# A change to a kernel

A Trainium2 kernel in raw Bass. Each change is traced through the code before it is run; then its result is given, and at the end why.

## The inputs

From the reference program:

~~~python
kernel_name = 'mk_adaln_ffn_d1_seqx_r4_ea4fd5'
_drawn_inputs = setup_inputs
def setup_inputs(seed: int=0):
    np.random.seed(seed)
    _w = jnp.asarray
    def _rec_inputs():
        import jax
        import jax.numpy as jnp
        _rk = jax.random.key(seed)
        x = -0.000125 + 0.9999 * jax.random.normal(jax.random.fold_in(_rk, 1), (32, 64, 1024), jnp.float32)
        _lenS = 64 - jax.random.randint(jax.random.fold_in(_rk, 7), (32,), 0, max(1, 64 // 4) + 1, jnp.int32)
        _lenS2 = 64 - jax.random.randint(jax.random.fold_in(_rk, 8), (32,), 0, max(1, 64 // 4) + 1, jnp.int32)
        itok_B_0_7 = jax.random.randint(jax.random.fold_in(_rk, 11), (32,), 0, 8, jnp.int32)
        return (x, itok_B_0_7)
    x, itok_B_0_7 = _rec_inputs()
    def _L0_cond_setup():
        import jax, jax.numpy as jnp
        import numpy as np
        TOP_K = 2
        LANG_BIAS = 5.0
        SCALING = 32.0 / 16.0
        LANGUAGE_PAD_ID = -1
        key = jax.random.key(seed)
        ks = jax.random.split(key, 6)
        B, T, D, O, E, R = (4, 512, 1024, 1024, 8, 16)
        x = jax.random.normal(ks[0], (B, T, D), dtype=jnp.float32)
        language_ids = jax.random.randint(ks[1], (B,), 0, E).astype(jnp.int64)
        W = jax.random.normal(ks[2], (O, D), dtype=jnp.float32) * (1.0 / np.sqrt(D))
        Wr = jax.random.normal(ks[3], (E, D), dtype=jnp.float32) * (1.0 / np.sqrt(D))
        A = jax.random.normal(ks[4], (E, R, D), dtype=jnp.float32) * (1.0 / np.sqrt(D))
        Bm = jax.random.normal(ks[5], (O, R), dtype=jnp.float32) * 0.0
        Bm = jnp.broadcast_to(Bm, (E, O, R)) + jax.random.normal(ks[5], (E, O, R), dtype=jnp.float32) * 0.02
        return {'x': x, 'language_ids': language_ids, 'W': W, 'Wr': Wr, 'A': A, 'B': Bm}
    _L0_cond_all = _L0_cond_setup()
    _L0_cond_in = {k: v for k, v in _L0_cond_all.items() if k in ('W', 'Wr', 'A', 'B')}
    del _L0_cond_all
    def _L0_ffn_setup():
        import jax, jax.numpy as jnp
        import numpy as np
        OUT, IN, RANK = (1024, 1024, 256)
        B, T = (4, 1024)
        key = jax.random.key(seed)
        kx, ku, ks, kv = jax.random.split(key, 4)
        x = jax.random.normal(kx, (B, T, IN), dtype=jnp.float32)
        U = jax.random.normal(ku, (OUT, RANK), dtype=jnp.float32) / np.sqrt(OUT)
        S = jax.random.uniform(ks, (RANK,), dtype=jnp.float32, minval=0.1, maxval=10.0)
        S = jnp.sort(S)[::-1]
        V = jax.random.normal(kv, (IN, RANK), dtype=jnp.float32) / np.sqrt(IN)
        return {'x': x, 'U': U, 'S': S, 'V': V}
    _L0_ffn_all = _L0_ffn_setup()
    _L0_ffn_in = {k: v for k, v in _L0_ffn_all.items() if k in ('U', 'S', 'V')}
    del _L0_ffn_all
    return {'x': x, 'itok_B_0_7': itok_B_0_7, 'L0_cond_W': _L0_cond_in['W'], 'L0_cond_Wr': _L0_cond_in['Wr'], 'L0_cond_A': _L0_cond_in['A'], 'L0_cond_B': _L0_cond_in['B'], 'L0_ffn_U': _L0_ffn_in['U'], 'L0_ffn_S': _L0_ffn_in['S'], 'L0_ffn_V': _L0_ffn_in['V']}
def setup_inputs(seed=0):
    import zlib
    import numpy as np
    out = dict(_drawn_inputs(seed))
    spreads = {}
    factors = {'L0_cond_Wr': 4.052}
    for name, (base, spread) in spreads.items():
        noise = np.random.default_rng([zlib.crc32(name.encode()), seed]).standard_normal(out[name].shape)
        drawn = base * np.exp(spread * noise) if base else spread * noise
        out[name] = jnp.asarray(drawn.astype(out[name].dtype))
    for name, factor in factors.items():
        out[name] = (out[name] * factor).astype(out[name].dtype)
    return out
~~~

## The kernel

This version passes the check below. Parts that the changes do not touch are left out, as marked.

~~~python
from contextlib import ExitStack
import concourse.bass as bass
from concourse import mybir
F32 = mybir.dt.float32
F32R = mybir.dt.float32r
I32 = mybir.dt.int32
U32 = mybir.dt.uint32
ALU = mybir.AluOpType
ACT = mybir.ActivationFunctionType
LANG_BIAS = 5.0
SCALING = 32.0 / 16.0
def adaln_ffn(nc, xt, x, ids, VW, W, AW, B, U, S, out):
    P = 128
    TILES, _, DC, _ = xt.shape
    D = DC * P
    E = 8
    ER = AW.shape[2] - E
    R = ER // E
    OC, _, HQ = W.shape
    O = OC * P
    RANK = U.shape[1] * P
    MC = RANK // P
    BANK = 512
    HALF = D // BANK
    CPB = BANK // P
    LOG = ER
    Z0 = ER + E
    COLS = ER + E + RANK
    TCOLS = ER + E + P
    MH = HQ // P
    WRING = 4
    XTR = 4
    XR = 6
    GATE_STEPS = 7
    FINS = 4
# ... lines 36 to 38 left out
    with ExitStack() as ctx:
        def sb(name, shape, dt):
            return ctx.enter_context(nc.sbuf_tensor(name, shape, dt))
        def bank(name):
            return ctx.enter_context(nc.psum_tensor(name, [P, BANK], F32))
        def sem(name):
            return ctx.enter_context(nc.semaphore(name))
# ... lines 46 to 85 left out
        zh = w_hi[:, :, :].rearrange("p c n -> p (c n)")[:, 0:2 * 7 * P].rearrange("p (q j n) -> p q j n", q=2, j=7)
        zl = w_lo[:, :, :].rearrange("p c n -> p (c n)")[:, 0:2 * 7 * P].rearrange("p (q j n) -> p q j n", q=2, j=7)
        w_flat = w_raw[:, :, :].rearrange("p c n -> p (c n)")
        b_raw = w_flat[:, 0:OC * ER].rearrange("p (c n) -> p c n", c=OC)
        zs = w_flat[:, 0:8 * P].rearrange("p (j n) -> p j n", n=P)
        blk = w_flat[:, 8 * P:16 * P].rearrange("p (q m n) -> p q m n", q=2, m=4)
        tr = w_flat[:, 16 * P:24 * P].rearrange("p (q m n) -> p q m n", q=2, m=4)
        u_raw = w_flat[:, OC * ER:OC * ER + MC * O].rearrange("p (m o) -> p m o", m=MC)
        y = vw_raw[:, :, :].rearrange("p c n -> p (c n)")[:, 0:MC * O].rearrange("p (m o) -> p m o", m=MC)
        tsum = vw_raw[:, :, :].rearrange("p c n -> p (c n)")[:, MC * O:2 * MC * O].rearrange("p (j n) -> p j n", n=BANK)
        ups = vw_raw[:, :, :].rearrange("p c n -> p (c n)")[:, 2 * MC * O:2 * MC * O + 3 * BANK].rearrange(
            "p (j n) -> p j n", n=BANK)
        th = v_hi[:, :, :].rearrange("p c n -> p (c n)").rearrange("p (j n) -> p j n", n=BANK)
# ... lines 99 to 104 left out
        zt_bank = [zt, gt]
        zt_v = [b[:, :].rearrange("p (m t n) -> p m t n", m=MC, t=2) for b in zt_bank]
        vw_load = [sem(f"vw_load{k}") for k in range(OC)]
        vw_rest_load = sem("vw_rest_load")
# ... lines 109 to 113 left out
        ids_load = sem("ids_load")
        xt_load = [sem(f"xt_load{j}") for j in range(XTR)]
        x_load = [sem(f"x_load{j}") for j in range(XR)]
        stored = [sem(f"stored{j}") for j in range(XR)]
# ... lines 118 to 139 left out
        xt_lo = sem("xt_lo")
        pj_done = sem("pj_done")
        xt_used = sem("xt_used")
        gate_step = sem("gate_step")
        dtop_ready = sem("dtop_ready")
        exp_done = sem("exp_done")
        gh_done = sem("gh_done")
        gt_done = sem("gt_done")
        blk_done = sem("blk_done")
        tr_load = sem("tr_load")
        tr_diag = sem("tr_diag")
        gt_hi = sem("gt_hi")
        gt_lo = sem("gt_lo")
        z_copied = sem("z_copied")
        zt_done = sem("zt_done")
        z_half_copied = sem("z_half_copied")
        zb_copied = sem("zb_copied")
        z0_done = sem("z0_done")
        sums_done = sem("sums_done")
        za_hi = sem("za_hi")
        za_lo = sem("za_lo")
        zb_hi = sem("zb_hi")
        zb_lo = sem("zb_lo")
        y_done = sem("y_done")
        tsum_done = sem("tsum_done")
# ... lines 165 to 172 left out
        LAST = TILES - 1
        PAIRS = TILES // 2
        LAG = 4
        SQ = 32
        SQS = P // SQ
        MOVES = 16 * SQS * (SQS - 1)
        PRODS = 7
        READS = 6
        ADDS = 3
        bank_a, bank_b, bank_c, bank_d = fin
        def w_chunk(i):
            return vw_raw[:, i // 2, RANK:RANK + HQ] if i % 2 == 0 else w_raw[:, i // 2, :]
        block = ctx.enter_context(nc.Block())
        @block.sync
        def _(sp):
            def load_w(k):
                sp.dma_start(w_raw[:, k, :], W[k, :, :]).then_inc(w_load[k], 16)
            def load_xt(t):
                if t >= XTR:
                    sp.wait_ge(xt_lo, t - XTR + 1)
                sp.dma_start(xt_raw[:, t % XTR, :, :], xt[t, :, :, :]).then_inc(xt_load[t % XTR], 16)
            def load_x(t):
                if t >= XR:
                    sp.wait_ge(stored[t % XR], 16 * (t // XR))
                sp.dma_start(x_all[:, t % XR, :], x_v[t, :, :]).then_inc(x_load[t % XR], 16)
            def store_pair(p):
                sp.wait_ge(fin_read, READS * p + 6)
                sp.dma_start(out_v[2 * p, :, :], x_all[:, (2 * p) % XR, :]).then_inc(stored[(2 * p) % XR], 16)
                sp.wait_ge(side_add, ADDS * p + 3)
                sp.dma_start(out_v[2 * p + 1, :, :], x_all[:, (2 * p + 1) % XR, :]).then_inc(stored[(2 * p + 1) % XR], 16)
            first = RANK + P
            sp.dma_start(vw_raw[:, 0, 0:first], VW[0, :, 0:first]).then_inc(vw_load[0], 16)
            load_w(0)
            load_w(1)
            for k in range(2, OC):
# ... lines 208 to 213 left out
                if k == 5:
                    load_xt(0)
                if k == 6:
                    sp.wait_ge(w_lo_done, 4)
                    sp.dma_start(b_raw, B).then_inc(b_load, 16)
            for t in range(1, XTR):
                load_xt(t)
            sp.dma_start(s_col[:, :], S).then_inc(s_load, 16)
            sp.wait_ge(w_lo_done, 12)
            sp.dma_start(u_raw, U).then_inc(u_load, 16)
            load_xt(XTR)
            for t in range(LAG):
                load_x(t)
            load_xt(XTR + 1)
            for t in range(LAG, XR):
                load_x(t)
            def move_blocks(p):
                sp.wait_ge(blk_done, 3 * p)
                for i in range(SQS):
                    for j in range(SQS):
                        if i != j:
                            sp.dma_start(tr[SQ * j:SQ * (j + 1), p % 2, :, SQ * i:SQ * (i + 1)],
                                         blk[SQ * i:SQ * (i + 1), p % 2, :, SQ * j:SQ * (j + 1)]).then_inc(tr_load, 16)
            for p in range(1, PAIRS):
                if 2 * p + XTR < TILES:
                    load_xt(2 * p + XTR)
                    load_xt(2 * p + 1 + XTR)
                if 2 * p >= XR:
                    load_x(2 * p)
                    load_x(2 * p + 1)
                if p < PAIRS - 1:
                    move_blocks(p)
                if p >= 2:
                    store_pair(p - 2)
            p = PAIRS - 2
            sp.wait_ge(fin_read, READS * p + 4)
            sp.dma_start(out_v[2 * p, :, 0:BANK], x_all[:, (2 * p) % XR, 0:BANK]).then_inc(stored[(2 * p) % XR], 16)
            sp.wait_ge(fin_read, READS * p + 5)
            sp.wait_ge(side_add, ADDS * p + 3)
            sp.dma_start(out_v[2 * p + 1, :, :], x_all[:, (2 * p + 1) % XR, :]).then_inc(stored[(2 * p + 1) % XR], 16)
            sp.wait_ge(fin_read, READS * p + 6)
# ... lines 255 to 260 left out
            for j in range(XR):
                n = len(range(j, TILES, XR)) + (2 if j == LAST % XR else 1 if j in ((LAST - 1) % XR, (LAST - 3) % XR) else 0)
                sp.wait_ge(stored[j], 16 * n)
        @block.gpsimd
        def _(pool):
# ... lines 266 to 272 left out
            def split_x(t):
                pool.wait_ge(xt_hi, t + 1)
                nc.gpsimd.tensor_sub(xT_lo[:, t % XTR, :, :], xt_raw[:, t % XTR, :, :],
                                     xT_hi[:, t % XTR, :, :].bitcast(F32)).then_inc(xt_lo, 1)
            def split_x_half(t, h):
                pool.wait_ge(xt_hi, t + 1)
                ks = slice(h * MH, (h + 1) * MH)
                op = nc.gpsimd.tensor_sub(xT_lo[:, t % XTR, ks, :], xt_raw[:, t % XTR, ks, :],
                                          xT_hi[:, t % XTR, ks, :].bitcast(F32))
                if h == 1:
                    op.then_inc(xt_lo, 1)
            def make_tsum(j):
                if j == 1:
                    pool.wait_ge(tsum_done, 1)
                if j == 3:
                    pool.wait_ge(tsum_done, 2)
                a, b = ((y[:, 0, BANK:], y[:, 0, 0:BANK]), (y[:, 1, BANK:], tsum[:, 0, :]),
                        (y[:, 1, BANK:], y[:, 0, BANK:]), (y[:, 1, 0:BANK], tsum[:, 1, :]))[j]
                nc.gpsimd.tensor_sub(tsum[:, j, :], a, b).then_inc(tsum_done, 1)
            def side(t, n, j):
                cols = slice(n * BANK, (n + 1) * BANK)
                pool.wait_ge(x_load[t % XR], 16 * (t // XR + 1))
                nc.gpsimd.tensor_add(x_all[:, t % XR, cols], x_all[:, t % XR, cols], ups[:, j, :]).then_inc(side_add, 1)
            def sides(p):
                pool.wait_ge(fin_read, READS * p + 1)
                side(2 * p + 1, 0, 1)
                side(2 * p, 1, 1)
                pool.wait_ge(fin_read, READS * p + 3)
                side(2 * p + 1, 1, 2)
# ... lines 302 to 306 left out
            split_x(3)
            pool.wait_ge(y_done, MC)
            make_tsum(0)
            make_tsum(1)
# ... lines 311 to 315 left out
            split_x(5)
            pool.wait_ge(us_lo_done, MC)
            split_x(6)
            split_x(7)
# ... lines 320 to 327 left out
        def _(pe):
            def triple(dst, l_hi, l_lo, r_hi, r_lo, first, last, shared=False):
                nc.tensor.matmul(dst, l_hi, r_hi, start=first, stop=False, skip_group_check=shared)
                nc.tensor.matmul(dst, l_hi, r_lo, start=False, stop=False, skip_group_check=shared)
                return nc.tensor.matmul(dst, l_lo, r_hi, start=False, stop=last, skip_group_check=shared)
            def p_dst(h, m):
                j = MH * h + m
                return fin[j // 2][:, RANK * (j % 2):RANK * (j % 2 + 1)]
# ... lines 336 to 357 left out
            def p_chunk_high_first(i):
                k, h = divmod(i, 2)
                pe.wait_ge(v_hi_done, k + 1)
                pe.wait_ge(w_hi_done, i + 1)
                for m in range(MH):
                    cols = slice(m * P, (m + 1) * P)
                    nc.tensor.matmul(p_dst(h, m), w_hi[:, i % WRING, cols], v_hi[:, k, :], start=False, stop=False,
                                     skip_group_check=True)
                pe.wait_ge(v_lo_done, k + 1)
                for m in range(MH):
                    cols = slice(m * P, (m + 1) * P)
                    nc.tensor.matmul(p_dst(h, m), w_hi[:, i % WRING, cols], v_lo[:, k, :], start=False, stop=False,
                                     skip_group_check=True)
                pe.wait_ge(w_lo_done, i + 1)
                for m in range(MH):
                    cols = slice(m * P, (m + 1) * P)
                    last = nc.tensor.matmul(p_dst(h, m), w_lo[:, i % WRING, cols], v_hi[:, k, :], start=False, stop=True,
                                            skip_group_check=True)
                last.then_inc(w_used, 1)
            def p_chunk(i):
                k, h = divmod(i, 2)
                pe.wait_ge(w_lo_done, i + 1)
                if h == 0:
                    pe.wait_ge(v_lo_done, k + 1)
                for m in range(MH):
                    cols = slice(m * P, (m + 1) * P)
                    last = triple(p_dst(h, m), w_hi[:, i % WRING, cols], w_lo[:, i % WRING, cols],
                                  v_hi[:, k, :], v_lo[:, k, :], False, True, shared=True)
                    if k == OC - 1 and m % 2 == 1:
                        last.then_inc(p_ready, 1)
                if k < OC - 1:
                    last.then_inc(w_used, 1)
            def project(t):
                q, r = t % 2, t % XTR
                pe.wait_ge(xt_lo, t + 1)
                if t >= 2:
                    pe.wait_ge(gh_done, t - 1)
                if 2 <= t < 4:
                    pe.wait_ge(z_copied, t - 1)
                for k in range(DC):
                    if t == 0 and k == 0:
                        pe.wait_ge(aw_lo, 1)
                    if t == 0 and k % 2 == 0:
                        pe.wait_ge(p_lo, k // 2 + 1)
                    last = triple(pj[q][:, 0:TCOLS], xT_hi[:, r, k, :], xT_lo[:, r, k, :],
                                  proj_hi[:, k, 0:TCOLS], proj_lo[:, k, 0:TCOLS], k == 0, k == DC - 1)
                    if t == 2 and k == MH:
                        mix(0)
                last.then_inc(pj_done, 1)
            def half_t(p):
                r = (2 * p) % XTR
                dst = zt_v[p % 2][:, 1, :, :]
                for k in range(DC):
                    last = triple(dst, proj_hi[:, k, TCOLS:COLS], proj_lo[:, k, TCOLS:COLS],
                                  xT_hi[:, r:r + 2, k, :], xT_lo[:, r:r + 2, k, :], k == 0, False, shared=True)
                    if k == MH + 1 and (p == 0 or p == PAIRS - 1):
                        pe.wait_ge(z_copied, 2 if p == 0 else 4)
                        for t in range(2):
                            nc.tensor.matmul(zt_v[p % 2][:, 0, t, :], z_sb[:, t, :], ident[:, :], start=False, stop=False,
                                             is_transpose=True, skip_group_check=True)
                last.then_inc(xt_used, 1)
            def zt_free(p):
                if p == 1:
                    pe.wait_ge(bv_lo_done, 1)
                if p == 2:
                    pe.wait_ge(za_lo, 1)
                if p >= 2:
                    pe.wait_ge(sums_done, 4 * (p - 1))
                if p >= 3:
                    pe.wait_ge(z_half_copied, p - 2)
            def transpose_gh(p):
                dst = gt if p == 0 else pj[0]
                pe.wait_ge(gh_done, 2 * p + 2)
                for t in range(2):
                    last = nc.tensor.transpose(dst[:, t * P:(t + 1) * P], gh[:, t, :], ident[:, :])
                last.then_inc(gt_done, 1)
            def mix(p):
                if p == 0:
                    pe.wait_ge(bv_lo_done, 1)
                pe.wait_ge(gt_lo, p + 1)
                for m in range(MC):
                    cols = slice(m * P, (m + 1) * P)
                    last = triple(zt_bank[p % 2][:, 2 * m * P:2 * (m + 1) * P], bv_hi[:, cols], bv_lo[:, cols],
                                  ghT_hi[:, :], ghT_lo[:, :], False, True, shared=True)
                last.then_inc(zt_done, 1)
            def product(p, dst, x, y_hi, y_lo, first, last):
                q = p % 2
                triple(dst[:, :], zh[:, q, x, :], zl[:, q, x, :], y_hi, y_lo, first, last, shared=True).then_inc(prod, 1)
            def us(m, n):
                cols = slice(n * BANK, (n + 1) * BANK)
                return us_hi[:, m, cols], us_lo[:, m, cols]
            def t_of(j):
                return th[:, j, :], tl[:, j, :]
            def free_bank(p, read_count):
                if p >= 1:
                    pe.wait_ge(fin_read, READS * (p - 1) + read_count)
            def p1(p):
                if p == 0:
                    pe.wait_ge(za_lo, 1)
                    pe.wait_ge(us_lo_done, 1)
                else:
                    pe.wait_ge(zb_lo, p + 1)
                free_bank(p, 4)
                product(p, bank_a, 0, *us(0, 0), True, False)
            def p6(p):
                if p == 0:
                    pe.wait_ge(zb_lo, 1)
                    pe.wait_ge(tl_done, 1)
                free_bank(p, 1)
                product(p, bank_b, 4, *t_of(1), True, True)
            def p7(p):
                if p == 0:
                    pe.wait_ge(tl_done, 2)
                free_bank(p, 5)
                product(p, bank_c, 5, *t_of(2), True, False)
            def p5(p):
                free_bank(p, 6)
                product(p, bank_d, 3, *t_of(0), True, False)
            def p2(p):
                if p == 0:
                    pe.wait_ge(us_lo_done, MC)
                pe.wait_ge(u_copied, p + 1)
                product(p, bank_a, 1, *us(1, 0), False, True)
            def p4(p):
                pe.wait_ge(fin_read, READS * p + 2)
                product(p, bank_c, 2, *t_of(3), False, True)
            def p3(p):
                pe.wait_ge(fin_read, READS * p + 3)
                product(p, bank_d, 6, *us(1, 1), False, True)
            def first_part(p):
                p1(p)
                p6(p)
                p7(p)
                p5(p)
                p2(p)
            def second_part(p):
                p4(p)
                p3(p)
            def expand(q, dst, x, lo, hi):
                for m in range(MC):
                    last = triple(dst[:, 0:hi - lo], zh[:, q, x + m, :], zl[:, q, x + m, :],
                                  us_hi[:, m, lo:hi], us_lo[:, m, lo:hi], m == 0, m == MC - 1)
                last.then_inc(end_prod, 1)
            def make_bv():
                pe.wait_ge(b_lo_done, 1)
                for c in range(OC):
                    last = triple(bv_ps, b_hi[:, c, :], b_lo[:, c, :], v_hi[:, c, :], v_lo[:, c, :],
                                  c == 0, c == OC - 1)
                last.then_inc(bv_done, 1)
# ... lines 507 to 518 left out
            make_bv()
            project(1)
            half_t(0)
            transpose_gh(0)
            for p in range(1, PAIRS):
                project(2 * p)
                project(2 * p + 1)
                zt_free(p)
                half_t(p)
                if p == PAIRS - 1:
                    mix(p - 1)
                if p >= 2:
                    first_part(p - 2)
                if 3 <= p < PAIRS - 1:
                    mix(p - 1)
                if p == PAIRS - 1:
                    transpose_gh(p)
                if p >= 2:
                    second_part(p - 2)
                if p == 2:
                    mix(1)
            p = PAIRS - 2
            q = (PAIRS - 1) % 2
            p1(p)
            p6(p)
            mix(PAIRS - 1)
            p7(p)
            p5(p)
            p2(p)
            second_part(p)
            pe.wait_ge(za_lo, 2)
            expand(q, bank_b, 0, 0, BANK)
            pe.wait_ge(fin_read, READS * p + 4)
            expand(q, bank_a, 0, BANK, D)
            pe.wait_ge(zb_lo, PAIRS)
            pe.wait_ge(fin_read, READS * p + 5)
            expand(q, bank_c, MC, 0, BANK)
            pe.wait_ge(fin_read, READS * p + 6)
            expand(q, bank_d, MC, BANK, BANK + BANK // 2)
            pe.wait_ge(end_read, 1)
            expand(q, bank_b, MC, BANK + BANK // 2, D)
        @block.scalar
        def _(act):
            def split_w(i):
                k, h = divmod(i, 2)
                if i == 0:
                    act.wait_ge(vw_rest_load, 16)
                    nc.scalar.copy(w_hi[:, 0, P:HQ], w_chunk(0)[:, P:HQ]).then_inc(w_hi_done, 1)
                    return
                if h == 1:
                    act.wait_ge(w_load[k], 16)
                if i >= WRING:
                    act.wait_ge(w_used, i - WRING + 1)
                nc.scalar.copy(w_hi[:, i % WRING, :], w_chunk(i)).then_inc(w_hi_done, 1)
            def split_v(k):
                act.wait_ge(vw_load[k], 16)
                nc.scalar.copy(v_hi[:, k, :], vw_raw[:, k, 0:RANK]).then_inc(v_hi_done, 1)
            def split_p(b):
                act.wait_ge(p_ready, b + 1)
                nc.scalar.copy(proj_hi[:, 2 * b:2 * b + 2, Z0:COLS],
                               fin[b][:, :].rearrange("p (c n) -> p c n", c=2)).then_inc(p_hi, 1)
            def split_x(t):
                act.wait_ge(xt_load[t % XTR], 16 * (t // XTR + 1))
                if t >= XTR:
                    act.wait_ge(xt_used, (t - XTR) // 2 + 1)
                nc.scalar.copy(xT_hi[:, t % XTR, :, :], xt_raw[:, t % XTR, :, :]).then_inc(xt_hi, 1)
            def split_us(m):
                nc.scalar.copy(us_hi[:, m, :], y[:, m, :]).then_inc(us_hi_done, 1)
            def make_y(m):
                nc.scalar.activation(y[:, m, :], u_raw[:, m, :], ACT.Copy, scale=s_col[:, m:m + 1]).then_inc(y_done, 1)
            def split_t(b):
                act.wait_ge(tsum_done, 2 * b + 2)
                nc.scalar.copy(th[:, 2 * b:2 * b + 2, :], tsum[:, 2 * b:2 * b + 2, :]).then_inc(th_done, 1)
            def zh_free(p):
                if p >= 2:
                    act.wait_ge(prod, PRODS * (p - 1))
            def split_za(p):
                act.wait_ge(zt_done, p + 1)
                zh_free(p)
                nc.scalar.copy(zh[:, p % 2, 0:MC, :], zt_v[p % 2][:, :, 0, :]).then_inc(za_hi, 1)
            def split_zb_plain(p):
                act.wait_ge(za_lo, 2)
                nc.scalar.copy(zh[:, p % 2, MC:2 * MC, :], zt_v[p % 2][:, :, 1, :]).then_inc(zb_hi, 1)
            def copy_half(p):
                act.wait_ge(zt_done, p + 1)
                act.wait_ge(zb_lo, p)
                nc.scalar.copy(zs[:, 1:3, :], zt_v[p % 2][:, 1, :, :]).then_inc(z_half_copied, 1)
            def split_zb(p):
                act.wait_ge(sums_done, 4 * p + 4)
                if p == 0:
                    nc.scalar.copy(zh[:, 0, 2:7, :], zs[:, 2:7, :]).then_inc(zb_hi, 1)
                else:
                    zh_free(p)
                    nc.scalar.copy(zh[:, p % 2, :, :], zs[:, 0:7, :]).then_inc(zb_hi, 1)
            def split_gh_moved(p):
                act.wait_ge(tr_load, MOVES * p)
                act.wait_ge(tr_diag, SQS * p)
                nc.scalar.copy(ghT_hi[:, :], tr[:, p % 2, 0:2, :]).then_inc(gt_hi, 1)
            def move_diagonal(p):
                act.wait_ge(blk_done, 3 * p)
                for i in range(SQS):
                    rows = slice(SQ * i, SQ * (i + 1))
                    nc.scalar.copy(tr[rows, p % 2, :, rows], blk[rows, p % 2, :, rows]).then_inc(tr_diag, 1)
            def copy_u(p):
                act.wait_ge(prod, PRODS * p + 1)
                if p >= 1:
                    act.wait_ge(fin_read, READS * (p - 1) + 1)
                nc.scalar.copy(ups[:, 0, :], bank_a[:, :]).then_inc(u_copied, 1)
            def split_gh(p):
                act.wait_ge(gt_done, 1 if p == 0 else 2)
                nc.scalar.copy(ghT_hi[:, :], (gt if p == 0 else pj[0])[:, 0:2 * P]).then_inc(gt_hi, 1)
            def copy_z(t):
                act.wait_ge(gate_step, GATE_STEPS * t + 1)
                nc.scalar.copy(z_sb[:, t % 2, :], pj[t % 2][:, Z0:TCOLS]).then_inc(z_copied, 1)
            def exp_top(s):
                act.wait_ge(dtop_ready, s + 1)
                nc.scalar.activation(etop[:, :], dtop[:, :], ACT.Exp, accum_out=esum[:, :]).then_inc(exp_done, 1)
            def pair(p):
                exp_top(2 * p)
                exp_top(2 * p + 1)
                if p >= 3:
                    split_gh_moved(p - 1)
                if p < PAIRS - 2:
                    split_x(2 * p + 4)
                copy_u(p - 2)
                if p == 2:
                    split_gh_moved(1)
                move_diagonal(p)
                if p < PAIRS - 2:
                    split_x(2 * p + 5)
                copy_half(p - 1)
                split_zb(p - 1)
            def last_pair(p):
                copy_z(2 * p)
                exp_top(2 * p)
                copy_z(2 * p + 1)
                exp_top(2 * p + 1)
                split_gh_moved(p - 1)
                copy_half(p - 1)
                copy_u(p - 2)
                split_zb(p - 1)
                split_gh(p)
            first = RANK + P
            act.dma_start(vw_raw[:, 0, first:], VW[0, :, first:]).then_inc(vw_rest_load, 16)
            act.dma_start(vw_raw[:, 1, :], VW[1, :, :]).then_inc(vw_load[1], 16)
            act.wait_ge(const, 3 + E)
            nc.scalar.activation(esum[:, :], iota_e[:, 0:1], ACT.Exp).then_inc(act_warm, 1)
            act.wait_ge(act_warm, 1)
            for i in range(2 * OC):
# ... lines 668 to 670 left out
                if i == OC:
                    act.wait_ge(aw_load, 16)
                    nc.scalar.copy(proj_hi[:, :, 0:Z0], aw_raw[:, :, :]).then_inc(aw_hi, 1)
                if i == OC + 2:
                    split_x(0)
                if i == OC + 4:
                    act.wait_ge(b_load, 16)
                    nc.scalar.copy(b_hi[:, :, :], b_raw).then_inc(b_hi_done, 1)
                if i == OC + 6:
                    split_x(1)
# ... lines 681 to 701 left out
            split_za(0)
            nc.scalar.copy(zs[:, 2, :], zt_v[0][:, 1, 1, :]).then_inc(zb_copied, 1)
            split_t(1)
            split_x(5)
            exp_top(2)
            split_zb(0)
            exp_top(3)
            move_diagonal(1)
# ... lines 710 to 718 left out
        def _(dve):
            def split_w(i):
                if i == 0:
                    dve.wait_ge(w_first_hi, 1)
                dve.wait_ge(w_hi_done, i + 1)
                nc.vector.tensor_sub(w_lo[:, i % WRING, :], w_chunk(i),
                                     w_hi[:, i % WRING, :].bitcast(F32)).then_inc(w_lo_done, 1)
            def split_v(k):
                dve.wait_ge(v_hi_done, k + 1)
                nc.vector.tensor_sub(v_lo[:, k, :], vw_raw[:, k, 0:RANK], v_hi[:, k, :].bitcast(F32)).then_inc(v_lo_done, 1)
            def split_p(b):
                dve.wait_ge(p_hi, b + 1)
                nc.vector.tensor_sub(proj_lo[:, 2 * b:2 * b + 2, Z0:COLS],
                                     fin[b][:, :].rearrange("p (c n) -> p c n", c=2),
                                     proj_hi[:, 2 * b:2 * b + 2, Z0:COLS].bitcast(F32)).then_inc(p_lo, 1)
            def split_us(m):
                dve.wait_ge(us_hi_done, m + 1)
                nc.vector.tensor_sub(us_lo[:, m, :], y[:, m, :], us_hi[:, m, :].bitcast(F32)).then_inc(us_lo_done, 1)
            def make_target():
                dve.wait_ge(ids_load, 16)
                dve.wait_ge(const, 3 + E)
                nc.vector.tensor_copy(ids_f[:, :], ids_i[:, :]).then_inc(setup, 1)
                dve.wait_ge(setup, 1)
                nc.vector.tensor_tensor(
                    target[:, :, :],
                    ids_f[:, :].rearrange("p (t o) -> p t o", o=1).to_broadcast([P, TILES, E]),
                    iota_e[:, :].rearrange("p (o e) -> p o e", o=1).to_broadcast([P, TILES, E]),
                    ALU.is_equal).then_inc(setup, 1)
            def gates_top(s):
# ... lines 748 to 762 left out
            def turn_z(t):
                nc.vector.transpose(blk[:, (t // 2) % 2, 2 + t % 2, :], pj[t % 2][:, Z0:TCOLS]).then_inc(blk_done, 1)
            def turn_gh(p):
                dve.wait_ge(gh_done, 2 * p + 2)
                nc.vector.transpose(blk[:, p % 2, 0:2, :], gh[:, :, :]).then_inc(blk_done, 1)
            def gates_apply(s):
                q = s % 2
# ... lines 770 to 783 left out
            def split_gh(p):
                dve.wait_ge(gt_hi, p + 1)
                nc.vector.tensor_sub(ghT_lo[:, :], (gt if p == 0 else pj[0])[:, 0:2 * P],
                                     ghT_hi[:, :].bitcast(F32)).then_inc(gt_lo, 1)
            def split_gh_moved(p):
                dve.wait_ge(gt_hi, p + 1)
                nc.vector.tensor_sub(ghT_lo[:, :].rearrange("p (t n) -> p t n", t=2), tr[:, p % 2, 0:2, :],
                                     ghT_hi[:, :].bitcast(F32).rearrange("p (t n) -> p t n", t=2)).then_inc(gt_lo, 1)
            def split_t(b):
                dve.wait_ge(th_done, b + 1)
                nc.vector.tensor_sub(tl[:, 2 * b:2 * b + 2, :], tsum[:, 2 * b:2 * b + 2, :],
                                     th[:, 2 * b:2 * b + 2, :].bitcast(F32)).then_inc(tl_done, 1)
            def split_za(p):
                dve.wait_ge(za_hi, 1 if p == 0 else 2)
                if p == 0:
                    dve.wait_ge(zb_copied, 1)
                nc.vector.tensor_sub(zl[:, p % 2, 0:MC, :], zt_v[p % 2][:, :, 0, :],
                                     zh[:, p % 2, 0:MC, :].bitcast(F32)).then_inc(za_lo, 1)
            def split_zb_plain(p):
                dve.wait_ge(zb_hi, p + 1)
                nc.vector.tensor_sub(zl[:, p % 2, MC:2 * MC, :], zt_v[p % 2][:, :, 1, :],
                                     zh[:, p % 2, MC:2 * MC, :].bitcast(F32)).then_inc(zb_lo, 1)
            def sums_first():
                nc.vector.tensor_add(zs[:, 3, :], zt_v[0][:, 0, 1, :], zs[:, 2, :]).then_inc(sums_done, 1)
                dve.wait_ge(sums_done, 1)
                nc.vector.tensor_sub(zs[:, 4, :], zs[:, 3, :], zt_v[0][:, 0, 0, :]).then_inc(sums_done, 1)
                dve.wait_ge(sums_done, 2)
                nc.vector.tensor_sub(zs[:, 5, :], zs[:, 2, :], zs[:, 4, :]).then_inc(sums_done, 1)
                nc.vector.tensor_sub(zs[:, 6, :], zt_v[0][:, 1, 0, :], zs[:, 4, :]).then_inc(sums_done, 1)
            def sums(p):
                n = 4 * p
                dve.wait_ge(zt_done, p + 1)
                dve.wait_ge(tr_load, MOVES * p)
                dve.wait_ge(tr_diag, SQS * p)
                dve.wait_ge(z_half_copied, p)
                nc.vector.tensor_add(zs[:, 0:8:7, :], zt_v[p % 2][:, 0, :, :], tr[:, p % 2, 2:4, :]).then_inc(z0_done, 1)
                dve.wait_ge(z0_done, p)
                nc.vector.tensor_add(zs[:, 3, :], zs[:, 7, :], zs[:, 2, :]).then_inc(sums_done, 1)
                dve.wait_ge(sums_done, n + 1)
                nc.vector.tensor_sub(zs[:, 4, :], zs[:, 3, :], zs[:, 0, :]).then_inc(sums_done, 1)
                dve.wait_ge(sums_done, n + 2)
                nc.vector.tensor_sub(zs[:, 5, :], zs[:, 2, :], zs[:, 4, :]).then_inc(sums_done, 1)
                nc.vector.tensor_sub(zs[:, 6, :], zs[:, 1, :], zs[:, 4, :]).then_inc(sums_done, 1)
            def split_zb(p):
                dve.wait_ge(zb_hi, p + 1)
                first = 2 if p == 0 else 0
                nc.vector.tensor_sub(zl[:, p % 2, first:7, :], zs[:, first:7, :],
                                     zh[:, p % 2, first:7, :].bitcast(F32)).then_inc(zb_lo, 1)
            def up(p, j):
                if j == 1:
                    dve.wait_ge(u_copied, p + 1)
                dve.wait_ge(prod, PRODS * p + j + 1)
                if p >= 1:
                    dve.wait_ge(side_add, ADDS * (p - 1) + 1 + j)
                if j == 2:
                    dve.wait_ge(fin_read, READS * p + 1)
                nc.vector.tensor_add(ups[:, j, :], (bank_b if j == 1 else bank_c)[:, :], ups[:, j - 1, :]).then_inc(fin_read, 1)
            def residual(p, src, after, t, n):
                cols = slice(n * BANK, (n + 1) * BANK)
                dve.wait_ge(x_load[t % XR], 16 * (t // XR + 1))
                dve.wait_ge(prod, PRODS * p + after)
                nc.vector.tensor_add(x_all[:, t % XR, cols], src[:, :], x_all[:, t % XR, cols]).then_inc(fin_read, 1)
            def xb1(p):
                residual(p, bank_d, 4, 2 * p + 1, 1)
            def xa0(p):
                residual(p, bank_a, 5, 2 * p, 0)
            def xb0(p):
                dve.wait_ge(side_add, ADDS * p + 1)
                residual(p, bank_c, 6, 2 * p + 1, 0)
            def xa1(p):
                dve.wait_ge(side_add, ADDS * p + 2)
                residual(p, bank_d, 7, 2 * p, 1)
            def residual_end(n, src, t, lo, hi):
                dve.wait_ge(x_load[t % XR], 16 * (t // XR + 1))
                dve.wait_ge(end_prod, n + 1)
                nc.vector.tensor_add(x_all[:, t % XR, lo:hi], src[:, 0:hi - lo], x_all[:, t % XR, lo:hi]).then_inc(end_read, 1)
            def gates(t):
                gates_top(t)
                if 2 <= t < TILES - 2:
                    turn_z(t)
                gates_apply(t)
            def pair_2():
                split_zb(0)
                split_us(1)
                gates(4)
                gates(5)
                turn_gh(2)
                up(0, 1)
                up(0, 2)
                xb1(0)
                split_gh_moved(1)
                xa0(0)
                xb0(0)
                xa1(0)
                sums(1)
            def pair(p):
                gates(2 * p)
                if p == 3:
                    split_zb(1)
                gates(2 * p + 1)
                turn_gh(p)
                split_gh_moved(p - 1)
                up(p - 2, 1)
                up(p - 2, 2)
                xb1(p - 2)
                xa0(p - 2)
                sums(p - 1)
                xb0(p - 2)
                xa1(p - 2)
                split_zb(p - 1)
            def last_pair(p):
                gates(2 * p)
                gates(2 * p + 1)
                split_gh_moved(p - 1)
                sums(p - 1)
                up(p - 2, 1)
                up(p - 2, 2)
                xb1(p - 2)
                xa0(p - 2)
                split_zb(p - 1)
                split_gh(p)
                xb0(p - 2)
                xa1(p - 2)
            dve.wait_ge(vw_load[0], 16)
            nc.vector.tensor_copy(w_hi[:, 0, 0:P], w_chunk(0)[:, 0:P]).then_inc(w_first_hi, 1)
            for i in range(2 * OC):
                if i % 2 == 0:
                    split_v(i // 2)
                split_w(i)
# ... lines 913 to 940 left out
            pair_2()
            for p in range(3, PAIRS - 1):
                pair(p)
            last_pair(PAIRS - 1)
            p = PAIRS - 2
            up(p, 1)
            split_za(PAIRS - 1)
            up(p, 2)
            split_zb_plain(PAIRS - 1)
            xb1(p)
            xa0(p)
            xb0(p)
            xa1(p)
            residual_end(0, bank_b, LAST - 1, 0, BANK)
# ... lines 955 to 958 left out
def kernel(**inputs):
# ... lines 960 to 962 left out
    P = 128
    x = np.ascontiguousarray(inputs["x"])
    NB, SEQ, D = x.shape
    TILES, DC = NB * SEQ // P, D // P
    A, Wr, B, U, S, V = (np.asarray(inputs[n]) for n in
                         ("L0_cond_A", "L0_cond_Wr", "L0_cond_B", "L0_ffn_U", "L0_ffn_S", "L0_ffn_V"))
    E, R, _ = A.shape
    O, RANK = V.shape
    OC = O // P
    W = np.asarray(inputs["L0_cond_W"]).reshape(P, OC, D)
# ... lines 973 to 986 left out
    for name, a in laid.items():
        a = np.ascontiguousarray(a)
        arrays["in_" + name] = a
        args.append(nc.dram_tensor("in_" + name, a.shape, mybir.dt.from_np(a.dtype), kind="ExternalInput").ap())
    out = nc.dram_tensor("out", x.shape, F32, kind="ExternalOutput")
# ... lines 992 to 995 left out
~~~

## The check

Each version is built for the chip and then run in the instruction-level simulator with its race detector on. The run must end, and the outputs must be finite and agree with the reference within bounds. A version can fail by a data race, a semaphore race, a deadlock, NaN or inf, wrong values, a read of memory that it has not written, or a refusal by the build. The simulator fills memory that was never written with NaN and refuses most reads of bytes that still belong to an earlier tile.

## Change 1, to the kernel above

~~~diff
--- before.py
+++ after.py
@@ -152,7 +152,6 @@
         gt_lo = sem("gt_lo")
         z_copied = sem("z_copied")
         zt_done = sem("zt_done")
-        z_half_copied = sem("z_half_copied")
         zb_copied = sem("zb_copied")
         z0_done = sem("z0_done")
         sums_done = sem("sums_done")
@@ -235,14 +234,17 @@
                             sp.dma_start(tr[SQ * j:SQ * (j + 1), p % 2, :, SQ * i:SQ * (i + 1)],
                                          blk[SQ * i:SQ * (i + 1), p % 2, :, SQ * j:SQ * (j + 1)]).then_inc(tr_load, 16)
             for p in range(1, PAIRS):
-                if 2 * p + XTR < TILES:
-                    load_xt(2 * p + XTR)
-                    load_xt(2 * p + 1 + XTR)
+                if p == 1:
+                    load_xt(2 + XTR)
+                    load_xt(3 + XTR)
+                if 2 * p + 2 + XTR < TILES:
+                    load_xt(2 * p + 2 + XTR)
+                    load_xt(2 * p + 3 + XTR)
+                if p < PAIRS - 1:
+                    move_blocks(p)
                 if 2 * p >= XR:
                     load_x(2 * p)
                     load_x(2 * p + 1)
-                if p < PAIRS - 1:
-                    move_blocks(p)
                 if p >= 2:
                     store_pair(p - 2)
             p = PAIRS - 2
@@ -410,6 +412,8 @@
                 for k in range(DC):
                     last = triple(dst, proj_hi[:, k, TCOLS:COLS], proj_lo[:, k, TCOLS:COLS],
                                   xT_hi[:, r:r + 2, k, :], xT_lo[:, r:r + 2, k, :], k == 0, False, shared=True)
+                    if k == MH - 1 and p == PAIRS - 1:
+                        mix(p - 1)
                     if k == MH + 1 and (p == 0 or p == PAIRS - 1):
                         pe.wait_ge(z_copied, 2 if p == 0 else 4)
                         for t in range(2):
@@ -419,12 +423,9 @@
             def zt_free(p):
                 if p == 1:
                     pe.wait_ge(bv_lo_done, 1)
-                if p == 2:
-                    pe.wait_ge(za_lo, 1)
                 if p >= 2:
+                    pe.wait_ge(za_lo, p - 1)
                     pe.wait_ge(sums_done, 4 * (p - 1))
-                if p >= 3:
-                    pe.wait_ge(z_half_copied, p - 2)
             def transpose_gh(p):
                 dst = gt if p == 0 else pj[0]
                 pe.wait_ge(gh_done, 2 * p + 2)
@@ -452,16 +453,14 @@
                 if p >= 1:
                     pe.wait_ge(fin_read, READS * (p - 1) + read_count)
             def p1(p):
+                pe.wait_ge(za_lo, p + 1)
                 if p == 0:
-                    pe.wait_ge(za_lo, 1)
                     pe.wait_ge(us_lo_done, 1)
-                else:
-                    pe.wait_ge(zb_lo, p + 1)
                 free_bank(p, 4)
                 product(p, bank_a, 0, *us(0, 0), True, False)
             def p6(p):
+                pe.wait_ge(zb_lo, p + 1)
                 if p == 0:
-                    pe.wait_ge(zb_lo, 1)
                     pe.wait_ge(tl_done, 1)
                 free_bank(p, 1)
                 product(p, bank_b, 4, *t_of(1), True, True)
@@ -525,8 +524,6 @@
                 project(2 * p + 1)
                 zt_free(p)
                 half_t(p)
-                if p == PAIRS - 1:
-                    mix(p - 1)
                 if p >= 2:
                     first_part(p - 2)
                 if 3 <= p < PAIRS - 1:
@@ -546,7 +543,7 @@
             p5(p)
             p2(p)
             second_part(p)
-            pe.wait_ge(za_lo, 2)
+            pe.wait_ge(za_lo, PAIRS)
             expand(q, bank_b, 0, 0, BANK)
             pe.wait_ge(fin_read, READS * p + 4)
             expand(q, bank_a, 0, BANK, D)
@@ -596,20 +593,21 @@
                 act.wait_ge(zt_done, p + 1)
                 zh_free(p)
                 nc.scalar.copy(zh[:, p % 2, 0:MC, :], zt_v[p % 2][:, :, 0, :]).then_inc(za_hi, 1)
+            def split_z_parts(p):
+                act.wait_ge(z0_done, p)
+                zh_free(p)
+                nc.scalar.copy(zh[:, p % 2, 0:MC, :], zt_v[p % 2][:, :, 0, :])
+                nc.scalar.copy(zh[:, p % 2, MC, :], zt_v[p % 2][:, 1, 1, :])
+                nc.scalar.copy(zs[:, MC, :], zt_v[p % 2][:, 1, 1, :]).then_inc(za_hi, 1)
             def split_zb_plain(p):
-                act.wait_ge(za_lo, 2)
+                act.wait_ge(za_lo, p + 1)
                 nc.scalar.copy(zh[:, p % 2, MC:2 * MC, :], zt_v[p % 2][:, :, 1, :]).then_inc(zb_hi, 1)
-            def copy_half(p):
-                act.wait_ge(zt_done, p + 1)
-                act.wait_ge(zb_lo, p)
-                nc.scalar.copy(zs[:, 1:3, :], zt_v[p % 2][:, 1, :, :]).then_inc(z_half_copied, 1)
             def split_zb(p):
                 act.wait_ge(sums_done, 4 * p + 4)
                 if p == 0:
                     nc.scalar.copy(zh[:, 0, 2:7, :], zs[:, 2:7, :]).then_inc(zb_hi, 1)
                 else:
-                    zh_free(p)
-                    nc.scalar.copy(zh[:, p % 2, :, :], zs[:, 0:7, :]).then_inc(zb_hi, 1)
+                    nc.scalar.copy(zh[:, p % 2, 3:7, :], zs[:, 3:7, :]).then_inc(zb_hi, 1)
             def split_gh_moved(p):
                 act.wait_ge(tr_load, MOVES * p)
                 act.wait_ge(tr_diag, SQS * p)
@@ -644,17 +642,17 @@
                 if p == 2:
                     split_gh_moved(1)
                 move_diagonal(p)
+                split_z_parts(p - 1)
                 if p < PAIRS - 2:
                     split_x(2 * p + 5)
-                copy_half(p - 1)
                 split_zb(p - 1)
             def last_pair(p):
                 copy_z(2 * p)
                 exp_top(2 * p)
+                split_gh_moved(p - 1)
                 copy_z(2 * p + 1)
                 exp_top(2 * p + 1)
-                split_gh_moved(p - 1)
-                copy_half(p - 1)
+                split_z_parts(p - 1)
                 copy_u(p - 2)
                 split_zb(p - 1)
                 split_gh(p)
@@ -794,7 +792,7 @@
                 nc.vector.tensor_sub(tl[:, 2 * b:2 * b + 2, :], tsum[:, 2 * b:2 * b + 2, :],
                                      th[:, 2 * b:2 * b + 2, :].bitcast(F32)).then_inc(tl_done, 1)
             def split_za(p):
-                dve.wait_ge(za_hi, 1 if p == 0 else 2)
+                dve.wait_ge(za_hi, p + 1)
                 if p == 0:
                     dve.wait_ge(zb_copied, 1)
                 nc.vector.tensor_sub(zl[:, p % 2, 0:MC, :], zt_v[p % 2][:, :, 0, :],
@@ -810,23 +808,29 @@
                 dve.wait_ge(sums_done, 2)
                 nc.vector.tensor_sub(zs[:, 5, :], zs[:, 2, :], zs[:, 4, :]).then_inc(sums_done, 1)
                 nc.vector.tensor_sub(zs[:, 6, :], zt_v[0][:, 1, 0, :], zs[:, 4, :]).then_inc(sums_done, 1)
-            def sums(p):
-                n = 4 * p
+            def add_z0(p):
                 dve.wait_ge(zt_done, p + 1)
                 dve.wait_ge(tr_load, MOVES * p)
                 dve.wait_ge(tr_diag, SQS * p)
-                dve.wait_ge(z_half_copied, p)
-                nc.vector.tensor_add(zs[:, 0:8:7, :], zt_v[p % 2][:, 0, :, :], tr[:, p % 2, 2:4, :]).then_inc(z0_done, 1)
-                dve.wait_ge(z0_done, p)
-                nc.vector.tensor_add(zs[:, 3, :], zs[:, 7, :], zs[:, 2, :]).then_inc(sums_done, 1)
+                nc.vector.tensor_add(zt_v[p % 2][:, 0, :, :], zt_v[p % 2][:, 0, :, :], tr[:, p % 2, 2:4, :]).then_inc(z0_done, 1)
+            def sums(p):
+                n = 4 * p
+                z = zt_v[p % 2]
+                dve.wait_ge(za_hi, p + 1)
+                nc.vector.tensor_add(zs[:, 3, :], z[:, 0, 1, :], zs[:, MC, :]).then_inc(sums_done, 1)
                 dve.wait_ge(sums_done, n + 1)
-                nc.vector.tensor_sub(zs[:, 4, :], zs[:, 3, :], zs[:, 0, :]).then_inc(sums_done, 1)
+                nc.vector.tensor_sub(zs[:, 4, :], zs[:, 3, :], z[:, 0, 0, :]).then_inc(sums_done, 1)
                 dve.wait_ge(sums_done, n + 2)
-                nc.vector.tensor_sub(zs[:, 5, :], zs[:, 2, :], zs[:, 4, :]).then_inc(sums_done, 1)
-                nc.vector.tensor_sub(zs[:, 6, :], zs[:, 1, :], zs[:, 4, :]).then_inc(sums_done, 1)
+                nc.vector.tensor_sub(zs[:, 5, :], z[:, 1, 1, :], zs[:, 4, :]).then_inc(sums_done, 1)
+                nc.vector.tensor_sub(zs[:, 6, :], z[:, 1, 0, :], zs[:, 4, :]).then_inc(sums_done, 1)
+            def split_z_parts(p):
+                nc.vector.tensor_sub(zl[:, p % 2, 0:MC, :], zt_v[p % 2][:, :, 0, :],
+                                     zh[:, p % 2, 0:MC, :].bitcast(F32))
+                nc.vector.tensor_sub(zl[:, p % 2, MC, :], zt_v[p % 2][:, 1, 1, :],
+                                     zh[:, p % 2, MC, :].bitcast(F32)).then_inc(za_lo, 1)
             def split_zb(p):
                 dve.wait_ge(zb_hi, p + 1)
-                first = 2 if p == 0 else 0
+                first = 2 if p == 0 else 3
                 nc.vector.tensor_sub(zl[:, p % 2, first:7, :], zs[:, first:7, :],
                                      zh[:, p % 2, first:7, :].bitcast(F32)).then_inc(zb_lo, 1)
             def up(p, j):
@@ -874,12 +878,13 @@
                 split_gh_moved(1)
                 xa0(0)
                 xb0(0)
+                add_z0(1)
                 xa1(0)
                 sums(1)
+                split_z_parts(1)
             def pair(p):
                 gates(2 * p)
-                if p == 3:
-                    split_zb(1)
+                split_zb(p - 2)
                 gates(2 * p + 1)
                 turn_gh(p)
                 split_gh_moved(p - 1)
@@ -887,19 +892,23 @@
                 up(p - 2, 2)
                 xb1(p - 2)
                 xa0(p - 2)
+                add_z0(p - 1)
+                xb0(p - 2)
                 sums(p - 1)
-                xb0(p - 2)
+                split_z_parts(p - 1)
                 xa1(p - 2)
-                split_zb(p - 1)
             def last_pair(p):
                 gates(2 * p)
+                split_zb(p - 2)
+                split_gh_moved(p - 1)
                 gates(2 * p + 1)
-                split_gh_moved(p - 1)
+                add_z0(p - 1)
                 sums(p - 1)
                 up(p - 2, 1)
                 up(p - 2, 2)
                 xb1(p - 2)
                 xa0(p - 2)
+                split_z_parts(p - 1)
                 split_zb(p - 1)
                 split_gh(p)
                 xb0(p - 2)
~~~

### Trace

1. The hunks in order.
- `z_half_copied` is removed.
- SP: `load_xt` is issued one pair earlier, and `move_blocks(p)` goes ahead of `load_x`.
- PE: `mix(6)` moves inside `half_t(7)` at `k == MH - 1`. `zt_free` waits on `za_lo, p - 1` and drops `z_half_copied`. `p1` waits on `za_lo`, `p6` on `zb_lo`, and the end expansion on `za_lo, PAIRS`.
- ACT: `copy_half` becomes `split_z_parts` (PSUM to zh[0:2], zh[2], zs[2]). `split_zb` shrinks to 3:7. `split_zb_plain` waits `p + 1`. `pair` and `last_pair` are reordered.
- DVE: `sums` is divided into `add_z0` (in place in the zt bank), `sums` and `split_z_parts`. `split_zb` starts at 3. The callers are reordered.

2. Constants: TILES = 16, PAIRS = 8, MC = 2, DC = 8, MH = 4. SP at p=1 loads 6, 7, 8, 9, then 10, 11 at p=2, and 14, 15 at p=4. At p=5, 2p+2+4 = 16 is not below 16. Every tile is loaded once.

3. Can the earlier loads block `move_blocks`? `load_xt(9)` at p=1 waits for `xt_lo` 6, that is split 5, which needs `half_t(0)`. At p=2, `load_xt(11)` needs `xt_lo` 8. Pool splits 6 and 7 follow `us_lo_done` 2, which DVE gives at the head of `pair_2`. At p=3, `load_xt(13)` needs split 9, which ACT issues in `pair(2)` after `split_z_parts(1)`. That chain needs the moves of pair 1 only, already issued, while the blocked one is `move_blocks(3)`. No cycle appears among these lines.

4. Pool's tail after `split_x(7)` is left out, so its order of `split_x(9)` and `sides(0)` is unseen. This matters: ACT's `split_x(9)` now follows `z0_done` 1, and DVE's `add_z0(1)` follows `xb0(0)`, which waits `side_add` 1. A pool order with split 9 ahead of `sides(0)` would close a cycle. The printed lines do not show such an order, so it remains a possibility only.

5. Do the z indices keep their meaning? The old zs[0], zs[1], zs[2] held (m,t) = (0,0), (1,0), (1,1). Now `zh[:, p % 2, 0:MC, :]` takes `zt_v[:, :, 0, :]`, which is (0,0) and (1,0), and zh[2] takes (1,1). The sums are 3 = z01+z11, 4 = 3−z00, 5 = z11−4, 6 = z10−4, as before. The old zs[7] is now z01 in PSUM after `add_z0`. Values match.

6. Operand legality: `add_z0` reads one PSUM and one SBUF tensor and writes fp32 PSUM at the same addresses. Each sum has one PSUM input. `z[:, 1, 1, :]` minus zs[4] pairs PSUM with SBUF. The Trainium skill's PSUM page allows VectorE at most one PSUM tensor input, and 4-byte writes are legal.

7. Does the in-place DVE write disturb accumulation? By the PSUM page, VectorE writes leave the written-bits alone. `add_z0(p)` follows `zt_done` p+1, so half and mix are finished. For p up to 5 the bank is next touched by `half_t(p+2)`, whose k=0 start clears the bits; its later mix, or for pair 7 the `z_sb` transposes ahead of the mix, then overwrites the m=0 columns. Stale sums do not leak.

8. Bank reuse: `half_t(3)` waits for `za_lo` 2 and `sums_done` 8. DVE's `split_z_parts(1)` is the last DVE reader of bank 1 and follows `sums(1)`. ACT's reads ended at `za_hi` 2, which DVE waited for. For p=7, `za_lo` 6 and `sums_done` 24 cover pair 5. For p=2, `za_lo` 1 plus `sums_done` 4 remain. Covered.

9. Can ACT and DVE collide in a zt bank? After `add_z0(1)` DVE does `xa1(0)` on bank_d, then `sums(1)` waits `za_hi` 2, attached to ACT's third copy. In `pair(p)` the gap holds `xb0` on bank_c. In `last_pair` `sums` comes next and waits. ACT touches that bank no more for that pair. ACT is strict FIFO on the skill page, so the third copy stands for the two before it.

10. Same-engine reads: z01 written by `add_z0` returns through `z0_done`, ACT, `za_hi`. zs[3] and zs[4] have `sums_done` n+1 and n+2. zs[2] is ACT's, ordered by `za_hi`. DVE's `split_z_parts` reads zh without its own wait, but `sums` before it waited on `za_hi`.

11. Overwriting zs: ACT's zs[2] for p=1 follows `z0_done` 1, after DVE's `split_zb(0)` at the head of `pair_2`. For p=4, ACT had waited `sums_done` 16, past the last reader of zs[2]. DVE's `sums(p)` writes zs[3:7] after `split_zb(p-1)`, which waited `zb_hi` p: in `pair(3)` `split_zb(1)` precedes `sums(2)`, and in `last_pair` `split_zb(5)` precedes `sums(6)`.

12. Overwriting zh and zl: `zh_free(p)` now sits in `split_z_parts`, waiting `prod` 7(p−1), all products of pair p−2. `split_zb` follows on ACT. DVE's zl writes follow `za_hi` or `zb_hi`, hence the same products. For p=6 the wait is 35, reached in PE's iteration 6. Ordered.

13. Product gates: `p1` uses x=0, ready at `za_lo`; `p2` (x=1) and `p4` (x=2) are also covered by it. `p6`, issued second, waits `zb_lo` p+1, covering x=3..6 for `p7`, `p5`, `p3`. Each product has its operands.

14. Counts: `za_hi` and `za_lo` get 1 from pair 0, one for each of pairs 1..6 (7), and 8 from `split_za(7)`. `split_za(7)`, the expansion and `split_zb_plain` all ask 8. `zb_hi` and `zb_lo` likewise reach 8.

15. Does `mix(6)` inside `half_t(7)` deadlock? It needs `gt_lo` 7. ACT's `split_gh_moved(6)` follows `exp_top(14)`; DVE's copy follows `gates(14)` and `split_zb(5)`. None needs `half_t(7)` past k=3. The `z_copied` 4 wait at k=5 then needs `copy_z(15)` and `gates(15)`, whose projection is finished. The mix writes bank 0 while the half accumulates in bank 1. The bodies of `gates_top` and `gates_apply` are partly unseen.

16. Is ghT free when ACT rewrites it earlier? `split_gh_moved(6)` comes after ACT's `split_z_parts(5)`, whose `z0_done` 5 implies `zt_done` 6, hence `mix(5)` finished. In `pair(p)` the same relation holds. tr and blk: reuse of a parity follows `add_z0(p-2)` on DVE, before `blk_done` 3p.

17. Tail: `add_z0(6)` precedes `up(5,1)`, whose `u_copied` 6 comes from `copy_u(5)` after `split_z_parts(6)`. PE's `p1(6)` needs `za_lo` 7, given after `xa0(5)` with `prod` 5 of pair 5. `xb0(5)` needs `p4(5)`, issued before `p1(6)`. No ring forms.

18. The printed code shows no fault. The riskiest new access is the in-place add in the zt bank with ACT and DVE reading it afterwards; `za_hi` and `zt_free`'s `za_lo, p - 1` close it. The residue is the unseen pool order of step 4. The forecast is a pass.

Verdict before the run: it passes the check (chance of passing: 83 in 100).

### Result

The version failed with a semaphore race.

~~~text
SemaphoreRace: Activation (I-1711) waits for semaphore $169 tr_load >= 192, which can be met by SP (I-97) (incremented it to 16), SP (I-98) (incremented it to 32), SP (I-99) (incremented it to 48), SP (I-100) (incremented it to 64), SP (I-101) (incremented it to 80), SP (I-102) (incremented it to 96), SP (I-103) (incremented it to 112), SP (I-104) (incremented it to 128), SP (I-105) (incremented it to 144), SP (I-106) (incremented it to 160), SP (I-107) (incremented it to 176), SP (I-108) (incremented it to 192) and also by SP (I-99) (incremented it to 48), SP (I-100) (incremented it to 64), SP (I-101) (incremented it to 80), SP (I-102) (incremented it to 96), SP (I-103) (incremented it to 112), SP (I-104) (incremented it to 128), SP (I-105) (incremented it to 144), SP (I-106) (incremented it to 160), SP (I-107) (incremented it to 176), SP (I-108) (incremented it to 192), SP (I-114) (inc
~~~

## Trying a fix

ACT's `split_gh_moved(1)` waits for `tr_load` 192. I-97 to I-108 are the twelve DMAs of `move_blocks(1)`, 12 * 16 = 192; I-114, where the message is cut, begins `move_blocks(2)`. Its guard, `blk_done` 6, comes from `turn_gh(2)`, which DVE reaches before `split_gh_moved(1)`, so its increments can stand in for unfinished ones. Before, `load_xt(8)` followed `move_blocks(1)` on SP, and ACT's `split_x(8)` waited for that load ahead of this wait; most likely that was the ordering lost by issuing it earlier. For p >= 3, moving `load_x` behind `move_blocks` likewise removed the `stored` wait on a later DMA. A repair must order each batch after the previous one's increments. A wait in `move_blocks` does so for every pair and keeps the new issue order.

~~~diff
--- before.py
+++ after.py
@@ -228,4 +228,6 @@
                 load_x(t)
             def move_blocks(p):
+                if p >= 2:
+                    sp.wait_ge(tr_load, MOVES * (p - 1))
                 sp.wait_ge(blk_done, 3 * p)
                 for i in range(SQS):
~~~

At SP's new wait only batches 1 to p-1 have been issued, exactly `MOVES * (p - 1)` in increments, so it is unambiguous. Every later increment then follows those that ACT or DVE counts, for pairs 1 to 6. SP waits only for DMAs already issued, so no ring arises, and no count or space changes. The remaining risk is a fault that the race hid, chiefly the left-out Pool order of `split_x(9)` against `sides(0)`. Chance of passing: 85 in 100.

The patched version passed the check.

The run confirms that one wait in `move_blocks` removes the race, and nothing further was hidden; it was not run on a chip. The patch cures the fault at all pairs. Ordering each batch after the previous one's increments was not the only possible repair, as the try put it: ordering it after the waits that count those increments would also do. It gives up overlap between consecutive batches of moves, and SP's later loads and stores queue behind the wait. The forecast's Pool order was a guess at left-out lines, and no deadlock came of it.

## Why change 1 failed

A wait for a count is safe from an uncounted increment when that increment follows the wait, and also when it follows the increments counted; it races only when it is ordered after neither. The rule is settled from the tools' source. Before the change the protection was indirect: completions of DMAs that SP had issued after the batch, the `stored` waits for p >= 3 and, most likely, the load that `split_x(8)` waits for at the failing wait. The skill's DMA page says that completion is not FIFO per issuing engine, so that order rested on which engines the later DMA used.

A chip could be harmed (not run): the DMA page reports stale data when two DMAs in flight share a semaphore, here stale `tr`.

The trace in hindsight. No step visited `tr_load`. Step 3 tested the moved SP lines only as a deadlock question, noting that its chain "needs the moves of pair 1 only". Step 14 counted `za_hi`, `za_lo`, `zb_hi` and `zb_lo` but left out the one DMA semaphore that successive pairs of moves share. Step 16 covered reuse of the `tr` and `blk` slots through `add_z0(p-2)`, whose own wait is on `tr_load`, and did not ask which increments meet `MOVES * p`. Step 13 was false in a detail that did no harm: for pair 0, `zh[2]` comes from `split_zb(0)` and is covered by `zb_lo` 1, which `p6(0)` waits for ahead of `p4(0)`, and not by `za_lo`. Step 18's "The printed code shows no fault" was false: the SP lines, the `tr_load` waits and the order on DVE are all printed.

It was assumed that a total of 192 means pair 1. Listing what SP must have seen before pair 2's first move gives `xt_lo` 7 and 8 and `blk_done` 6. None of the printed lines feeding these waits on `tr_load`.

Step 4's possible pool cycle was not met: the patched version passes with that order untouched.

To carry over. When DMA issues are reordered on a queue, check for each cumulative DMA semaphore that the next batch's increments are ordered after the earlier batch's increments, or after every wait that counts them. Where neither holds for a wait that counts only the earlier batch, and the waiting engine does not already know that batch's increments through another wait (as before the change), add such an order, for example a wait on the earlier batch's full count before the next issue, or give each batch in flight its own semaphore.
